# A change to a kernel

A Trainium2 kernel in raw Bass. Each change is traced through the code before it is run; then its result is given, and at the end why.

## The inputs

From the reference program:

~~~python
kernel_name = 'mk_cond_resid_d4_seqx_r8_6dbbe5'
~~~

The reference program's inputs, by name, type and shape:

~~~text
x: float32 [32, 32, 256]
cond_2048: float32 [32, 256]
L0_cond_coupling: float32 [256, 256]
L0_cond_bias: float32 [256]
L1_cond_W_ih: float32 [256, 768]
L1_cond_W_hh: float32 [256, 768]
L1_cond_b_ih: float32 [768]
L1_cond_b_hh: float32 [768]
L3_cond_rms_weight: float32 [256]
L3_cond_Wk: float32 [256, 256]
L3_cond_Wo: float32 [256, 256]
L3_cond_ln_gamma: float32 [256]
L3_cond_ln_beta: float32 [256]
~~~

## The kernel

This version passes the check below.

~~~python
from contextlib import ExitStack
import numpy as np
import concourse.bass as bass
from concourse import mybir
F32 = mybir.dt.float32
BF16 = mybir.dt.bfloat16
F16 = mybir.dt.float16
I32 = mybir.dt.int32
ALU = mybir.AluOpType
ACT = mybir.ActivationFunctionType
AX_X = mybir.AxisListType.X
P = 128
B, T, N = 32, 32, 256
R = N // P
J = 4
W = R * B
TILES = B // 4
FIRST = 3
HALFWAY = 14
PEEL = 3
NBLK = 8
EPS = 1e-6
DT, EPSN, ALPHA, BETA, CLAMP = 0.01, 0.08, 0.7, 0.8, 20.0
C = 0.5 * DT
SHIFT = ALPHA / BETA
def stage_coefficients():
    e = np.eye(5)
    p, q1, q2, q3, q4 = e
    a = EPSN * C
    p2 = p + a * (q1 - BETA * p)
    p3 = p + a * (q2 - BETA * p2)
    p4 = p + 2 * a * (q3 - BETA * p3)
    pn = p + a / 3 * ((q1 - BETA * p) + 2 * (q2 - BETA * p2) + 2 * (q3 - BETA * p3) + (q4 - BETA * p4))
    l3 = q1 - C * p2
    l4 = (q1 - 2 * C * p3) / 2
    lf = (-q1 + q2 + 2 * q3 + q4) / 3 - C / 3 * p4
    return l3, l4, lf, pn
L3C, L4C, LFC, PNC = (tuple(float(v) for v in x) for x in stage_coefficients())
PU = 2 * PNC[4]
K_ID, K_FEAT, K_IND, K_BD, K_HALF, K_END = 0, 128, 130, 162, 178, 182
def constants():
    k = np.zeros((P, K_END), np.float32)
    k[:, K_ID:K_ID + P] = np.eye(P)
    p = np.arange(P)
    for r in range(R):
        k[:, K_FEAT + r] = -(P * r + p)
    k[p, K_IND + (p // T) * NBLK + (p % T) // (T // NBLK)] = 1
    k[p, K_BD + p // NBLK] = 1
    k[:, K_HALF:K_HALF + 4] = -0.5
    bsel = np.zeros((P, P), np.float32)
    for part in range(3):
        for j in range(J):
            for s in range(2):
                bsel[32 * part + 2 * j + s, 32 * j:32 * j + 32] = 1
    return k, bsel
def build(nc, x, cond, cond_t, coup_t, l0_bias, w_ih, w_hh, gate_b, rms_w, wk_t, wo_t, gamma, beta, konst, kbsel, out):
    with ExitStack() as ctx:
        def sb(name, shape, dt=F32):
            return ctx.enter_context(nc.sbuf_tensor(name, shape, dt))
        def ps(name, shape, dt=F32):
            return ctx.enter_context(nc.psum_tensor(name, shape, dt))
        def sem(name):
            return ctx.enter_context(nc.semaphore(name))
        kon = sb("kon", [P, K_END])
        bselw = sb("bselw", [P, P])
        bselb = sb("bselb", [P, P], BF16)
        coup = sb("coup", [P, R, N])
        condT = sb("condT", [P, W])
        x3 = sb("x3", [P, TILES, N])
        xT = sb("xT", [P, T, W])
        drv = sb("drv", [P, T, W])
        drv3 = sb("drv3", [P, T, W])
        lb = sb("lb", [P, R])
        dbias = sb("dbias", [P, 2, R])
        q1raw = sb("q1raw", [P, W])
        q1 = sb("q1", [P, W])
        q2 = sb("q2", [P, W])
        q3 = sb("q3", [P, W])
        q4h = sb("q4h", [P, W])
        pu = sb("pu", [P, W])
        pn = sb("pn", [P, 2, W])
        psum_acc = sb("pacc", [P, 3, W])
        t_full = sb("t_full", [P, W])
        sq = sb("sq", [P, W])
        g3 = sb("g3", [P, W])
        base = sb("base", [P, W])
        gp = sb("gp", [P, 3, W])
        gpf = sb("gpf", [P, W])
        z = sb("z", [P, 3, W])
        zf = sb("zf", [P, W])
        lin3 = sb("lin3", [P, W])
        lin4 = sb("lin4", [P, 2, W])
        linf = sb("linf", [P, 3, W])
        q1f = sb("q1f", [P, W])
        wih = sb("wih", [P, R, J, 192])
        whh = sb("whh", [P, R, J, 192])
        bsrc = sb("bsrc", [8, N])
        bres = sb("bres", [8, N])
        bprt = sb("bprt", [8, N], BF16)
        bmov = sb("bmov", [P, N], BF16)
        x1 = sb("x1", [P, 2, W])
        hT = sb("hT", [P, W])
        hB = sb("hB", [P, W])
        rz = sb("rz", [P, 2, 64])
        zg = sb("zg", [P, 64])
        zc = sb("zc", [P, 64])
        rn = sb("rn", [P, 64])
        pre = sb("pre", [P, 64])
        ng = sb("ng", [P, 64])
        un = sb("un", [P, 64])
        zh = sb("zh", [P, 64])
        x2 = sb("x2", [P, R, B, T])
        gridn = sb("gridn", [P, 64])
        gridx = sb("gridx", [P, 64])
        ixb = sb("ixb", [P, B * N])
        dist = sb("dist", [P, R, N])
        hat = sb("hat", [P, B * R * N])
        wkT = sb("wkT", [P, 2, N])
        woT = sb("woT", [P, 2, N])
        rmsb = sb("rmsb", [P, N])
        qvb = sb("qvb", [P, N])
        qk = sb("qk", [P, N])
        gam = sb("gam", [P, N])
        bet = sb("bet", [P, N])
        x3b = drv[:, :, :].rearrange("p t w -> p (t w)").rearrange("p (g n) -> p g n", g=TILES)
        blk = sb("blk", [P, 2, N])
        blkT = sb("blkT", [P, 2, 2, P])
        junk = sb("junk", [P, 2, 2, N])
        ss = sb("ss", [P, 2])
        ms = sb("ms", [P, 2])
        sc = sb("sc", [P, 2])
        rs = sb("rs", [P, 2])
        score = sb("score", [P, 2, 32])
        soft = sb("soft", [P, 2, 4, 32])
        mx = sb("mx", [P, 2, 3, 4])
        attc = sb("attc", [P, 2, 32])
        attw = sb("attw", [P, 2, 4 * P])
        val = sb("val", [P, 2, N])
        st6 = sb("st6", [P, TILES, 6])
        mv = sb("mv", [P, TILES, 2])
        rstd = sb("rstd", [P, TILES])
        vare = sb("vare", [P, TILES])
        nmean = sb("nmean", [P, TILES])
        nbias = sb("nbias", [P, TILES])
        nrm = xT[:, :, :].rearrange("p t w -> p (t w)").rearrange("p (g n) -> p g n", g=TILES)
        yout = drv3[:, :, :].rearrange("p t w -> p (t w)").rearrange("p (g n) -> p g n", g=TILES)
        p_l0 = ps("p_l0", [P, 512])
        p_gru = [ps(f"p_gru{i}", [P, 512]) for i in range(2)]
        p_x = ps("p_x", [P, 512])
        p_x3 = ps("p_x3", [P, 4, 2, N])
        scratch = nc.dram_tensor("grid_scratch", [B, N], F32, kind="Internal").ap()
        ident = kon[:, K_ID:K_ID + P]
        ld_coup, ld_cond, ld_kon = sem("ld_coup"), sem("ld_cond"), sem("ld_kon")
        ld_grid, ld_ih, ld_hh, ld_bias, ld_att, ld_kb = sem("ld_grid"), sem("ld_ih"), sem("ld_hh"), sem("ld_bias"), sem("ld_att"), sem("ld_kb")
        ld_first, ld_x, ld_ix = sem("ld_first"), sem("ld_x"), sem("ld_ix")
        zeroed, grid_step, grid_ready, grid_out = sem("zeroed"), sem("grid_step"), sem("grid_ready"), sem("grid_out")
        dbias_ready, drv_ready = sem("dbias_ready"), sem("drv_ready")
        part_ready, rest_ready, bias_ready, bias_act, qk_ready = sem("part_ready"), sem("rest_ready"), sem("bias_ready"), sem("bias_act"), sem("qk_ready")
        q_ready, q_kept, clipped, t_ready = sem("q_ready"), sem("q_kept"), sem("clipped"), sem("t_ready")
        sq_ready, g3_ready, base_ready, coupled = sem("sq_ready"), sem("g3_ready"), sem("base_ready"), sem("coupled")
        lin_done, p_ready = sem("lin_done"), sem("p_ready")
        sp2_ready, sp3_ready, sp4_ready, spf_ready = sem("sp2_ready"), sem("sp3_ready"), sem("sp4_ready"), sem("spf_ready")
        z2_ready, z3_ready, z4_ready, zf_ready, q1f_ready, lfa_ready = (
            sem("z2_ready"), sem("z3_ready"), sem("z4_ready"), sem("zf_ready"), sem("q1f_ready"), sem("lfa_ready"))
        x1_ready, x2_ready, x2_last, zh_ready = sem("x1_ready"), sem("x2_ready"), sem("x2_last"), sem("zh_ready")
        gate_psum, rz_ready, zg_ready, zc_ready, n_ready = sem("gate_psum"), sem("rz_ready"), sem("zg_ready"), sem("zc_ready"), sem("n_ready")
        rn_ready, pre_ready, un_ready, hB_ready, hT_ready = (
            sem("rn_ready"), sem("pre_ready"), sem("un_ready"), sem("hB_ready"), sem("hT_ready"))
        dist_ready, hat_ready = sem("dist_ready"), sem("hat_ready")
        x3_psum, x3_act, x3_dve, x3b_ready = sem("x3_psum"), sem("x3_act"), sem("x3_dve"), sem("x3b_ready")
        blk_psum, blk_ready, blkT_psum, blkT_ready = sem("blk_psum"), sem("blk_ready"), sem("blkT_psum"), sem("blkT_ready")
        key_psum, val_psum, val_ready, ss_ready, sc_ready, ms_ready, rs_ready, score_ready = (
            sem("key_psum"), sem("val_psum"), sem("val_ready"), sem("ss_ready"), sem("sc_ready"), sem("ms_ready"),
            sem("rs_ready"), sem("score_ready"))
        soft_step, exp_ready, attw_ready, y_psum = sem("soft_step"), sem("exp_ready"), sem("attw_ready"), sem("y_psum")
        stat_done, mv_ready, var_ready, rstd_ready, nbias_ready, nrm_act, nrm_dve, gam_pool, y_pool, y_dve, stored = (
            sem("stat_done"), sem("mv_ready"), sem("var_ready"), sem("rstd_ready"), sem("nbias_ready"), sem("nrm_act"), sem("nrm_dve"),
            sem("gam_pool"), sem("y_pool"), sem("y_dve"), sem("stored"))
        LIN = ["pa", "l3", "pb", "l4a", "lfb", "l4b", "pc", "lfc", "pd"]
        def lin_count(t, name):
            return len(LIN) * t + LIN.index(name) + 1
        q_of = {1: q1, 2: q2, 3: q3, 4: q4h}
        q_psum = p_x[:, 0:W]
        CUBIC = {1: -C / 3, 2: -C / 3, 3: -C / 3, 4: -2 * C / 9}
        SELF = {1: 1.0, 2: 0.0, 3: 0.0, 4: 2 * LFC[4]}
        SOFT = 7
        block = ctx.enter_context(nc.Block())
        @block.sync
        def _(sp):
            sp.dma_start(coup[:, :, :], coup_t).then_inc(ld_coup, 16)
            sp.dma_start(lb[:, :], l0_bias).then_inc(ld_cond, 16)
            sp.dma_start(xT[:, 0:FIRST, :], x[:, 0:FIRST, :]).then_inc(ld_first, 16)
            sp.dma_start(xT[:, FIRST:T, :], x[:, FIRST:T, :]).then_inc(ld_x, 16)
            sp.dma_start(bsrc[:, :], gate_b).then_inc(ld_bias, 16)
            sp.dma_start(bselw[:, :], kbsel).then_inc(ld_kb, 16)
            sp.dma_start(wih[:, :, :, :], w_ih).then_inc(ld_ih, 16)
            sp.dma_start(whh[:, :, :, :], w_hh).then_inc(ld_hh, 16)
            sp.wait_ge(grid_ready, 1)
            sp.dma_start(scratch.rearrange("b (q f) -> (b q) f", f=64), gridx[:, :]).then_inc(grid_out, 16)
            sp.wait_ge(grid_out, 16)
            flat = scratch.rearrange("b n -> (b n)")
            for h in range(4):
                seg = B * N // 4
                sp.dma_start(ixb[:, seg * h:seg * (h + 1)],
                             flat[seg * h:seg * (h + 1)].partition_broadcast(P)).then_inc(ld_ix, 16)
            sp.dma_start(wkT[:, :, :], wk_t).then_inc(ld_att, 16)
            sp.dma_start(woT[:, :, :], wo_t).then_inc(ld_att, 16)
            sp.dma_start(rmsb[:, :], rms_w.partition_broadcast(P)).then_inc(ld_att, 16)
            sp.dma_start(gam[:, :], gamma.partition_broadcast(P)).then_inc(ld_att, 16)
            sp.dma_start(bet[:, :], beta.partition_broadcast(P)).then_inc(ld_att, 16)
            sp.dma_start(qvb[:, :], cond[1, :].partition_broadcast(P)).then_inc(ld_att, 16)
            for g in (0, 1, 4, 5):
                if g < 2:
                    sp.wait_ge(y_pool, g + 1)
                else:
                    sp.wait_ge(y_dve, g + 1)
                sp.dma_start(out[4 * g:4 * g + 4, :, :].rearrange("b t n -> (b t) n"), yout[:, g, :]).then_inc(stored, 16)
            sp.wait_ge(stored, 16 * TILES)
        @block.scalar
        def _(act):
            act.dma_start(condT[:, :], cond_t).then_inc(ld_cond, 16)
            act.dma_start(kon[:, :], konst).then_inc(ld_kon, 16)
            act.dma_start(gridn[:, :], cond.rearrange("b (q f) -> (b q) f", f=64)).then_inc(ld_grid, 16)
            def scale_p(t, which):
                act.wait_ge(p_ready, t + 1)
                if which == "f":
                    nc.scalar.mul(gpf[:, :], pu[:, :], -PU * LFC[0]).then_inc(spf_ready, 1)
                elif which == 2:
                    nc.scalar.mul(gp[:, 0, :], pu[:, :], PU * C).then_inc(sp2_ready, 1)
                else:
                    nc.scalar.mul(gp[:, 1, :], pu[:, :], -PU * L3C[0]).then_inc(sp3_ready, 1)
                    nc.scalar.mul(gp[:, 2, :], pu[:, :], -PU * L4C[0]).then_inc(sp4_ready, 1)
            def hat_dist(b, r):
                nc.scalar.activation(dist[:, r, :], ixb[:, bass.ds(b * N, N)], ACT.Abs,
                                     bias=kon[:, K_FEAT + r:K_FEAT + r + 1]).then_inc(dist_ready, 1)
            def hat_weight(b, r):
                act.wait_ge(dist_ready, b * R + (r + 1))
                nc.scalar.activation(hat[:, bass.ds(b * R * N + r * N, N)], dist[:, r, :], ACT.Relu,
                                     bias=1.0, scale=-1.0).then_inc(hat_ready, 1)
            def bias_part(n):
                if n == 0:
                    act.wait_ge(zeroed, 2)
                    act.wait_ge(ld_bias, 16)
                    nc.scalar.copy(bmov[0:8, :], bsrc[:, :]).then_inc(part_ready, 1)
                else:
                    act.wait_ge(rest_ready, 1)
                    nc.scalar.copy(bprt[:, :], bres[:, :]).then_inc(part_ready, 1)
                    nc.scalar.copy(bmov[32:40, :], bres[:, :]).then_inc(bias_act, 1)
            def gate_rz(u):
                act.wait_ge(gate_psum, u + 1)
                nc.scalar.activation(rz[:, :, :].rearrange("p g f -> p (g f)"), p_gru[u_parity[0]][:, 64:192],
                                     ACT.Tanh, scale=0.5).then_inc(rz_ready, 1)
                act.wait_ge(rz_ready, u + 1)
                if u + 2 < T:
                    scale_p(u + 2, "f")
                nc.scalar.activation(zg[:, :], rz[:, 1, :], ACT.Copy, bias=0.5, scale=0.5).then_inc(zg_ready, 1)
                nc.scalar.activation(zc[:, :], rz[:, 1, :], ACT.Copy, bias=-0.5, scale=0.5).then_inc(zc_ready, 1)
            def gate_n(u):
                act.wait_ge(pre_ready, u + 1)
                nc.scalar.activation(ng[:, :], pre[:, :], ACT.Tanh).then_inc(n_ready, 1)
            u_parity = [0]
            def step(t, network, gates, hats):
                u_parity[0] = t % 2
                for s in range(1, 5):
                    if network:
                        src = q1raw[:, :] if s == 1 else q_psum
                        scale = 2.0 if s == 4 else 1.0
                        act.wait_ge(q_ready, t * 4 + s)
                        if s > 1:
                            nc.scalar.activation(sq[:, :], src, ACT.Square, scale=scale).then_inc(sq_ready, 1)
                        nc.scalar.activation(t_full[:, :], src, ACT.Tanh, scale=scale).then_inc(t_ready, 1)
                        if s == 1:
                            act.wait_ge(clipped, t + 1)
                            nc.scalar.activation(sq[:, :], q1[:, :], ACT.Square, scale=scale).then_inc(sq_ready, 1)
                    if s == 1:
                        if gates:
                            gate_rz(t - 2)
                        elif network:
                            scale_p(t, "f")
                    if t == 0 and s == 1:
                        bias_part(0)
                    if t == 0 and s == 3:
                        bias_part(1)
                    if s == 4 and t == 0:
                        act.wait_ge(ld_kb, 16)
                        nc.scalar.copy(bselb[:, :], bselw[:, :]).then_inc(bias_act, 1)
                    if s == 2:
                        if gates:
                            gate_n(t - 2)
                        if hats:
                            if t == PEEL:
                                act.wait_ge(ld_ix, 16 * 4)
                            hat_dist(t - PEEL, 0)
                    if s == 3:
                        if hats:
                            hat_weight(t - PEEL, 0)
                            hat_dist(t - PEEL, 1)
                    if s == 4:
                        if hats:
                            hat_weight(t - PEEL, 1)
                        if network and t != T - 1:
                            scale_p(t + 1, 2)
                            scale_p(t + 1, 34)
            scale_p(0, 2)
            scale_p(0, 34)
            for t in range(PEEL):
                step(t, True, t >= 2, False)
            for t in range(PEEL, T):
                step(t, True, True, True)
            def hat_batch(b):
                act.wait_ge(hat_ready, b * R)
                hat_dist(b, 0)
                hat_dist(b, 1)
                hat_weight(b, 0)
                hat_weight(b, 1)
            step(T, False, True, False)
            hat_batch(T - 3)
            act.wait_ge(hat_ready, (T - 2) * R)
            hat_dist(T - 2, 0)
            step(T + 1, False, True, False)
            hat_dist(T - 2, 1)
            hat_weight(T - 2, 0)
            hat_weight(T - 2, 1)
            hat_batch(T - 1)
            def sampled(g):
                act.wait_ge(x3_psum, g + 1)
                nc.scalar.copy(x3[:, g, :], p_x3[:, g % 4, g // 4, :]).then_inc(x3_act, 1)
            def keys(h):
                act.wait_ge(blkT_psum, h + 1)
                nc.scalar.copy(blkT[:, h, :, :].rearrange("p c n -> p (c n)"), p_l0[:, h * N:h * N + N]).then_inc(blkT_ready, 1)
            def squares(h):
                act.wait_ge(key_psum, h + 1)
                nc.scalar.activation(junk[:, h, 0, :], p_gru[h][:, 0:N], ACT.Square, scale=N ** -0.5,
                                     accum_out=ss[:, h:h + 1]).then_inc(ss_ready, 1)
                act.wait_ge(val_psum, h + 1)
                nc.scalar.copy(val[:, h, :], p_gru[1 - h][:, N:2 * N]).then_inc(val_ready, 1)
            def exps(h):
                act.wait_ge(soft_step, SOFT * h + 3)
                nc.scalar.activation(soft[:, h, 2, :], soft[:, h, 1, :], ACT.Exp).then_inc(exp_ready, 1)
            def norms(m):
                act.wait_ge(nbias_ready, m // 2 + 1)
                for g in (2 * m, 2 * m + 1):
                    nc.scalar.activation(nrm[:, g, :], p_x3[:, g % 4, g // 4, :], ACT.Identity, bias=nbias[:, g:g + 1],
                                         scale=rstd[:, g:g + 1]).then_inc(nrm_act, 1)
            def block_sums(h):
                act.wait_ge(blk_psum, h + 1)
                nc.scalar.copy(blk[:, h, :], p_x[:, 0:N]).then_inc(blk_ready, 1)
            sampled(0)
            sampled(2)
            sampled(4)
            block_sums(0)
            keys(0)
            squares(0)
            sampled(6)
            block_sums(1)
            exps(0)
            keys(1)
            squares(1)
            exps(1)
            norms(0)
            norms(2)
            for n, g in enumerate((2, 3, 6, 7)):
                act.wait_ge(y_dve, n + 1)
                act.dma_start(out[4 * g:4 * g + 4, :, :].rearrange("b t n -> (b t) n"), yout[:, g, :]).then_inc(stored, 16)
        @block.tensor
        def _(pe):
            def couple():
                for rm in range(R):
                    for rnn in range(R):
                        for j in range(J):
                            ins = nc.tensor.matmul(p_l0[32 * j:32 * j + 32, 32 * rnn:32 * rnn + 32],
                                                   coup[:, rm, P * rnn + 32 * j:P * rnn + 32 * j + 32], t_full[:, 32 * rm:32 * rm + 32],
                                                   start=rnn == 0 and rm == 0, stop=rm == R - 1, skip_group_check=True)
                return ins
            def gate_bias(par):
                nc.tensor.matmul(p_gru[par][:, 0:N], bselb[:, :], bmov[:, :], start=True, stop=False, skip_group_check=True)
            def gate_x(par, r):
                for j in range(J):
                    nc.tensor.matmul(p_gru[par][32 * j:32 * j + 32, 0:192], x1[:, par, 32 * r:32 * r + 32],
                                     wih[:, r, j, :], start=False, stop=False, skip_group_check=True)
            def gate_h(par, r):
                for j in range(J):
                    ins = nc.tensor.matmul(p_gru[par][32 * j:32 * j + 32, 64:256], hT[:, 32 * r:32 * r + 32],
                                           whh[:, r, j, :], start=False, stop=(r == R - 1),
                                           skip_group_check=True)
                if r == R - 1:
                    ins.then_inc(gate_psum, 1)
            def keep_warm(bank, count):
                for _ in range(count):
                    nc.tensor.matmul(bank, bselb[:, :], bmov[:, :], start=True, stop=True, skip_group_check=True)
            def step(t, network, products, par):
                for s in range(1, 5):
                    if network:
                        pe.wait_ge(t_ready, t * 4 + s)
                        if s > 1:
                            pe.wait_ge(q_kept, t * 3 + (s - 1))
                        couple().then_inc(coupled, 1)
                    if products:
                        if s == 1:
                            gate_bias(par)
                            pe.wait_ge(x1_ready, t)
                            gate_x(par, 0)
                        if s == 2:
                            gate_x(par, 1)
                        if s == 3:
                            pe.wait_ge(hT_ready, t)
                            gate_h(par, 0)
                        if s == 4:
                            gate_h(par, 1)
            pe.wait_ge(ld_coup, 16)
            step(0, True, False, 1)
            pe.wait_ge(bias_ready, 1)
            pe.wait_ge(bias_act, 2)
            pe.wait_ge(ld_ih, 16)
            pe.wait_ge(ld_hh, 16)
            step(1, True, True, 0)
            with pe.Fori(2, T, 2) as t:
                step(t, True, True, 1)
                step(t + 1, True, True, 0)
            step(T, False, True, 1)
            pe.wait_ge(ld_att, 16 * 6)
            pe.wait_ge(q_ready, 4 * T + 1)
            def sample(g):
                pe.wait_ge(hat_ready, (4 * g + 4) * R)
                if g >= 4:
                    pe.wait_ge(x3_dve if g % 2 else x3_act, (g - 4) // 2 + 1)
                for r in range(R):
                    for j in range(J):
                        b = 4 * g + j
                        ins = nc.tensor.matmul(p_x3[32 * j:32 * j + 32, g % 4, g // 4, :], x2[:, r, b, :],
                                               hat[:, (b * R + r) * N:(b * R + r + 1) * N],
                                               start=(r == 0 and g < 4), stop=False, skip_group_check=True)
                    for j in range(J):
                        b = 4 * g + j
                        ins = nc.tensor.matmul(p_x3[32 * j:32 * j + 32, g % 4, g // 4, P * r:P * r + P], x2[:, r, b, :], ident,
                                               start=False, stop=(r == R - 1), skip_group_check=True)
                ins.then_inc(x3_psum, 1)
            def block_sums(h):
                if h == 1:
                    pe.wait_ge(blk_ready, 1)
                for g in range(4 * h, 4 * h + 4):
                    pe.wait_ge(x3_dve if g % 2 else x3_act, g // 2 + 1)
                    j = g % 4
                    ins = nc.tensor.matmul(p_x[32 * j:32 * j + 32, 0:N], kon[:, K_IND:K_IND + 32],
                                           x3[:, g, :], start=True, stop=True, skip_group_check=True)
                ins.then_inc(blk_psum, 1)
            def turn(h):
                pe.wait_ge(blk_ready, h + 1)
                for c in range(2):
                    c0 = (h * 2 + c) * P
                    ins = nc.tensor.transpose(p_l0[:, c0:c0 + P], blk[:, h, P * c:P * c + P], ident)
                ins.then_inc(blkT_psum, 1)
            def keys(h):
                pe.wait_ge(blkT_ready, h + 1)
                if h == 1:
                    pe.wait_ge(val_ready, 1)
                for c in range(2):
                    ins = nc.tensor.matmul(p_gru[h][:, 0:N], blkT[:, h, c, :], wkT[:, c, :], start=(c == 0), stop=(c == 1),
                                           skip_group_check=True)
                ins.then_inc(key_psum, 1)
            def values(h):
                if h == 1:
                    pe.wait_ge(sc_ready, 1)
                for c in range(2):
                    ins = nc.tensor.matmul(p_gru[1 - h][:, N:2 * N], blkT[:, h, c, :], woT[:, c, :], start=(c == 0), stop=(c == 1),
                                           skip_group_check=True)
                ins.then_inc(val_psum, 1)
            def attend(h):
                pe.wait_ge(val_ready, h + 1)
                for g in range(4):
                    if g % 2 == 0:
                        pe.wait_ge(attw_ready, 2 * h + g // 2 + 1)
                    if h == 1:
                        pe.wait_ge(nrm_act if g < 2 else nrm_dve, g % 2 + 1)
                    nc.tensor.matmul(p_x3[:, g, h, :], attw[:, h, P * g:P * g + P], val[:, h, :], start=False, stop=True,
                                     skip_group_check=True).then_inc(y_psum, 1)
            keep_warm(p_x3[:, 3, 0, :], 5)
            pe.wait_ge(ld_kon, 16)
            pe.wait_ge(x2_ready, T - 1)
            pe.wait_ge(x2_last, 1)
            for g in range(5):
                sample(g)
            block_sums(0)
            sample(5)
            turn(0)
            sample(6)
            keys(0)
            values(0)
            sample(7)
            block_sums(1)
            turn(1)
            keep_warm(p_x[:, 0:N], 4)
            keys(1)
            attend(0)
            values(1)
            keep_warm(p_l0[:, 0:N], 12)
            attend(1)
        @block.gpsimd
        def _(pool):
            nc.gpsimd.memset(bmov[:, :], 0.0).then_inc(zeroed, 1)
            nc.gpsimd.memset(score[:, :, :], 0.0).then_inc(zeroed, 1)
            pool.wait_ge(ld_grid, 16)
            nc.gpsimd.tensor_scalar(gridn[:, :], gridn[:, :], 1.0, 0.5 * (N - 1), ALU.add, ALU.mult).then_inc(grid_step, 1)
            pool.wait_ge(grid_step, 1)
            nc.gpsimd.tensor_scalar(gridx[:, :], gridn[:, :], 0.0, float(N - 1), ALU.max, ALU.min).then_inc(grid_ready, 1)
            pool.wait_ge(ld_cond, 32)
            nc.gpsimd.tensor_scalar(pu[:, :], condT[:, :], -SHIFT, 1.0 / PU, ALU.add, ALU.mult).then_inc(p_ready, 1)
            for n, c in enumerate((C, C / 3)):
                ins = nc.gpsimd.tensor_scalar(dbias[:, n, :], lb[:, :], -SHIFT, c, ALU.add, ALU.mult)
            ins.then_inc(dbias_ready, 1)
            pool.wait_ge(dbias_ready, 1)
            pool.wait_ge(ld_first, 16)
            driven = [0]
            def drive(first, last, third):
                c, dst = ((C, drv), (C / 3, drv3))[third]
                for r in range(R):
                    ins = nc.gpsimd.tensor_scalar(dst[:, first:last, 32 * r:32 * r + 32], xT[:, first:last, 32 * r:32 * r + 32],
                                                  c, dbias[:, third, r:r + 1], ALU.mult, ALU.add)
                ins.then_inc(drv_ready, 1)
                driven[0] += 1
                pool.wait_ge(drv_ready, driven[0])
            def bias_rest(source, part, out_ap, signal):
                pool.wait_ge(part_ready, part)
                nc.gpsimd.tensor_tensor(out_ap, source, (bmov[0:8, :], bprt[:, :])[part - 1], ALU.subtract).then_inc(signal, 1)
            def z2(t):
                pool.wait_ge(sp2_ready, t + 1)
                nc.gpsimd.tensor_tensor(z[:, 0:1, :], drv[:, bass.ds(t, 1), :], gp[:, 0:1, :], ALU.subtract).then_inc(z2_ready, 1)
            def step(t, network, inputs, gates):
                if network:
                    pool.wait_ge(sp3_ready, t + 1)
                    nc.gpsimd.tensor_tensor(z[:, 1, :], drv[:, t, :], gp[:, 1, :], ALU.subtract).then_inc(z3_ready, 1)
                pool.wait_ge(clipped, t + 1)
                if inputs:
                    if not network:
                        pool.wait_ge(x2_ready, t - 2)
                    nc.gpsimd.tensor_tensor(x1[:, (t - 1) % 2, :], xT[:, t - 1, :], q1[:, :], ALU.add).then_inc(x1_ready, 1)
                if network:
                    pool.wait_ge(sp4_ready, t + 1)
                    nc.gpsimd.tensor_tensor(z[:, 2, :], drv[:, t, :], gp[:, 2, :], ALU.subtract).then_inc(z4_ready, 1)
                    nc.gpsimd.tensor_scalar(q1f[:, :], q1[:, :], LFC[1], 0.0, ALU.mult, ALU.add).then_inc(q1f_ready, 1)
                    if t == 0:
                        drive(0, FIRST, 1)
                    pool.wait_ge(spf_ready, t + 1)
                    nc.gpsimd.tensor_tensor(zf[:, :], drv3[:, t, :], gpf[:, :], ALU.subtract).then_inc(zf_ready, 1)
                    pool.wait_ge(q1f_ready, t + 1)
                    pool.wait_ge(zf_ready, t + 1)
                    nc.gpsimd.tensor_tensor(linf[:, 0, :], zf[:, :], q1f[:, :], ALU.add).then_inc(lfa_ready, 1)
                if t == 0:
                    bias_rest(bsrc[:, :], 1, bres[:, :], rest_ready)
                    pool.wait_ge(rest_ready, 1)
                    bias_rest(bres[:, :], 2, bmov[64:72, :], bias_ready)
                    pool.wait_ge(bias_ready, 1)
                if gates:
                    keep(t)
                if t == 1:
                    pool.wait_ge(ld_x, 16)
                    drive(FIRST, T, 0)
                elif t in (2, 3):
                    drive((FIRST, HALFWAY)[t - 2], (HALFWAY, T)[t - 2], 1)
                if gates:
                    mix(t)
                if network:
                    pool.wait_ge(lin_done, lin_count(t, "pd"))
                    nc.gpsimd.tensor_scalar(pu[:, :], pn[:, 1, :], (-CLAMP - SHIFT) / PU, (CLAMP - SHIFT) / PU,
                                            ALU.max, ALU.min).then_inc(p_ready, 1)
                    if t != T - 1:
                        z2(t + 1)
            def keep(t):
                pool.wait_ge(zg_ready, t - 1)
                pool.wait_ge(hB_ready, t - 1)
                nc.gpsimd.tensor_tensor(zh[:, :], zg[:, :], hB[:, :], ALU.mult).then_inc(zh_ready, 1)
                if t < T:
                    pool.wait_ge(zc_ready, t - 1)
                    pool.wait_ge(n_ready, t - 1)
                    nc.gpsimd.tensor_tensor(un[:, :], zc[:, :], ng[:, :], ALU.mult).then_inc(un_ready, 1)
            def mix(t):
                pool.wait_ge(hT_ready, t)
                nc.gpsimd.tensor_tensor(x2[:, :, :, bass.ds(t - 2, 1)],
                                        x1[:, t % 2, :].rearrange("p (r b o) -> p r b o", r=R, o=1),
                                        hT[:, :].rearrange("p (r b o) -> p r b o", r=R, o=1), ALU.add).then_inc(x2_ready, 1)
            drive(0, FIRST, 0)
            z2(0)
            for t in range(T + 1):
                step(t, t < T, t >= 1, t >= 2)
            keep(T + 1)
            pool.wait_ge(ld_att, 16 * 6)
            nc.gpsimd.tensor_tensor(qk[:, :], rmsb[:, :], qvb[:, :], ALU.mult).then_inc(qk_ready, 1)
            def shifted(g):
                pool.wait_ge(x3_dve if g % 2 else x3_act, g // 2 + 1)
                nc.gpsimd.tensor_tensor(x3b[:, g, :], x3[:, g, :], bet[:, :], ALU.add).then_inc(x3b_ready, 1)
            def key_rms(h):
                pool.wait_ge(ms_ready, h + 1)
                nc.gpsimd.tensor_tensor(rs[:, h:h + 1], ms[:, h:h + 1], kon[:, K_HALF:K_HALF + 1], ALU.pow).then_inc(rs_ready, 1)
            def deviation(m):
                two = slice(2 * m, 2 * m + 2)
                pool.wait_ge(var_ready, m + 1)
                nc.gpsimd.tensor_tensor(rstd[:, two], vare[:, two], kon[:, K_HALF:K_HALF + 2], ALU.pow).then_inc(rstd_ready, 1)
                if m % 2 == 0:
                    pool.wait_ge(rstd_ready, m + 1)
                    nc.gpsimd.tensor_tensor(nbias[:, two], nmean[:, two], rstd[:, two], ALU.mult).then_inc(nbias_ready, 1)
            def times_gamma(m):
                for g in (2 * m, 2 * m + 1):
                    pool.wait_ge(nrm_act, m + g % 2 + 1)
                    nc.gpsimd.tensor_tensor(nrm[:, g, :], nrm[:, g, :], gam[:, :], ALU.mult).then_inc(gam_pool, 1)
            def plus_shifted(m):
                for g in (2 * m, 2 * m + 1):
                    pool.wait_ge(gam_pool, g + 1)
                    nc.gpsimd.tensor_tensor(yout[:, g, :], nrm[:, g, :], x3b[:, g, :], ALU.add).then_inc(y_pool, 1)
            for g in range(4):
                shifted(g)
            key_rms(0)
            for g in range(4, 8):
                shifted(g)
            key_rms(1)
            deviation(0)
            times_gamma(0)
            deviation(1)
            plus_shifted(0)
            deviation(2)
            deviation(3)
            times_gamma(2)
        @block.vector
        def _(dve):
            dve.wait_ge(ld_cond, 32)
            nc.vector.tensor_copy(q1raw[:, :], condT[:, :]).then_inc(q_ready, 1)
            nc.vector.tensor_copy(q1[:, :], condT[:, :]).then_inc(clipped, 1)
            nc.vector.tensor_copy(hT[:, :], condT[:, :]).then_inc(hT_ready, 1)
            nc.vector.transpose(hB[:, :], condT[:, :]).then_inc(hB_ready, 1)
            def linear(out_ap, in0, scalar, in1):
                nc.vector.scalar_tensor_tensor(out=out_ap, in0=in0, scalar=scalar, in1=in1, op0=ALU.mult,
                                               op1=ALU.add).then_inc(lin_done, 1)
            def cubic(t, s):
                dve.wait_ge(sq_ready, t * 4 + s)
                nc.vector.scalar_tensor_tensor(out=g3[:, :], in0=sq[:, :], scalar=-3.0 + SELF[s] / CUBIC[s], in1=q_of[s][:, :], op0=ALU.add,
                                               op1=ALU.mult).then_inc(g3_ready, 1)
            def base_sum(t, s):
                lin = {1: z[:, 0, :], 2: lin3[:, :], 3: lin4[:, 1, :], 4: linf[:, 2, :]}[s]
                dve.wait_ge(g3_ready, t * 4 + s)
                nc.vector.scalar_tensor_tensor(out=base[:, :], in0=g3[:, :], scalar=CUBIC[s], in1=lin, op0=ALU.mult,
                                               op1=ALU.add).then_inc(base_ready, 1)
            def next_q(t, s):
                dve.wait_ge(base_ready, t * 4 + s)
                dve.wait_ge(coupled, t * 4 + s)
                u = C if s < 4 else C / 3
                dsts = (q1raw[:, :],) if s == 4 else (q_psum, q_of[s + 1][:, :])
                for dst, signal in zip(dsts, (q_ready, q_kept)):
                    nc.vector.scalar_tensor_tensor(out=dst, in0=p_l0[:, 0:W], scalar=u, in1=base[:, :], op0=ALU.mult,
                                                   op1=ALU.add).then_inc(signal, 1)
            def clip(t):
                dve.wait_ge(q_ready, t * 4 + 1)
                nc.vector.tensor_scalar(q1[:, :], q1raw[:, :], -CLAMP, CLAMP, ALU.max, ALU.min).then_inc(clipped, 1)
            def cell_rn(u, par):
                dve.wait_ge(rz_ready, u + 1)
                nc.vector.scalar_tensor_tensor(out=rn[:, :], in0=rz[:, 0, :], scalar=1.0, in1=p_gru[par][:, 192:256],
                                               op0=ALU.add, op1=ALU.mult).then_inc(rn_ready, 1)
            def cell_pre(u, par):
                dve.wait_ge(rn_ready, u + 1)
                nc.vector.scalar_tensor_tensor(out=pre[:, :], in0=rn[:, :], scalar=0.5, in1=p_gru[par][:, 0:64],
                                               op0=ALU.mult, op1=ALU.add).then_inc(pre_ready, 1)
            def cell_un(u):
                dve.wait_ge(n_ready, u + 1)
                nc.vector.scalar_tensor_tensor(out=un[:, :], in0=zg[:, :], scalar=-1.0, in1=ng[:, :], op0=ALU.add,
                                               op1=ALU.mult).then_inc(un_ready, 1)
            def cell_h(u):
                dve.wait_ge(un_ready, u + 1)
                nc.vector.tensor_tensor(hB[:, :], zh[:, :], un[:, :], ALU.subtract).then_inc(hB_ready, 1)
            def cell_t(u):
                dve.wait_ge(hB_ready, u + 2)
                nc.vector.transpose(hT[:, :], hB[:, :]).then_inc(hT_ready, 1)
            def step(t, gates):
                par = t % 2
                if t:
                    clip(t)
                dve.wait_ge(clipped, t + 1)
                dve.wait_ge(p_ready, t + 1)
                linear(psum_acc[:, 0, :], pu[:, :], PU * PNC[0] / PNC[1], q1[:, :])
                cubic(t, 1)
                dve.wait_ge(z3_ready, t + 1)
                linear(lin3[:, :], q1[:, :], L3C[1], z[:, 1, :])
                base_sum(t, 1)
                if gates:
                    cell_rn(t - 2, par)
                next_q(t, 1)
                if gates:
                    cell_pre(t - 2, par)
                dve.wait_ge(q_kept, t * 3 + 1)
                linear(psum_acc[:, 1, :], psum_acc[:, 0, :], PNC[1] / PNC[2], q2[:, :])
                cubic(t, 2)
                dve.wait_ge(z4_ready, t + 1)
                linear(lin4[:, 0, :], q1[:, :], L4C[1], z[:, 2, :])
                base_sum(t, 2)
                dve.wait_ge(lfa_ready, t + 1)
                linear(linf[:, 1, :], q2[:, :], LFC[2], linf[:, 0, :])
                next_q(t, 2)
                if gates:
                    cell_h(t - 2)
                dve.wait_ge(q_kept, t * 3 + 2)
                linear(lin4[:, 1, :], q2[:, :], L4C[2], lin4[:, 0, :])
                cubic(t, 3)
                if gates:
                    cell_t(t - 2)
                base_sum(t, 3)
                linear(psum_acc[:, 2, :], psum_acc[:, 1, :], PNC[2] / PNC[3], q3[:, :])
                next_q(t, 3)
                linear(linf[:, 2, :], q3[:, :], LFC[3], linf[:, 1, :])
                dve.wait_ge(q_kept, t * 3 + 3)
                linear(pn[:, 1, :], psum_acc[:, 2, :], PNC[3] / PU, q4h[:, :])
                cubic(t, 4)
                base_sum(t, 4)
                next_q(t, 4)
            for t in range(T):
                step(t, t >= 2)
            clip(T)
            for k in (T, T + 1):
                cell_rn(k - 2, k % 2)
                cell_pre(k - 2, k % 2)
                cell_un(k - 2)
                dve.wait_ge(zh_ready, k - 1)
                cell_h(k - 2)
                cell_t(k - 2)
            dve.wait_ge(x1_ready, T)
            dve.wait_ge(hT_ready, T + 1)
            nc.vector.tensor_tensor(x2[:, :, :, T - 1:T], x1[:, (T + 1) % 2, :].rearrange("p (r b o) -> p r b o", r=R, o=1),
                                    hT[:, :].rearrange("p (r b o) -> p r b o", r=R, o=1), ALU.add).then_inc(x2_last, 1)
            def sampled(g):
                dve.wait_ge(x3_psum, g + 1)
                nc.vector.tensor_copy(x3[:, g, :], p_x3[:, g % 4, g // 4, :]).then_inc(x3_dve, 1)
            def scores(h):
                dve.wait_ge(ss_ready, h + 1)
                nc.vector.tensor_scalar(ms[:, h:h + 1], ss[:, h:h + 1], EPS, None, ALU.add).then_inc(ms_ready, 1)
                dve.wait_ge(qk_ready, 1)
                nc.vector.tensor_tensor_reduce(out=junk[:, h, 1, :], in0=p_gru[h][:, 0:N], in1=qk[:, :], scale=1.0, scalar=0.0,
                                               op0=ALU.mult, op1=ALU.add, accum_out=sc[:, h:h + 1]).then_inc(sc_ready, 1)
            def scores_end(h):
                dve.wait_ge(zeroed, 2)
                dve.wait_ge(sc_ready, h + 1)
                dve.wait_ge(rs_ready, h + 1)
                nc.vector.tensor_tensor(score[:, h, 0:1], sc[:, h:h + 1], rs[:, h:h + 1], ALU.mult).then_inc(score_ready, 1)
            def four(ap):
                return ap.rearrange("p (b n) -> p b n", n=NBLK)
            def spread(ap):
                return ap.rearrange("p (b o) -> p b o", o=1).broadcast_to([P, 4, NBLK])
            def softmax_max(h):
                base_step = SOFT * h
                dve.wait_ge(score_ready, h + 1)
                nc.vector.transpose(soft[:, h, 0, :], score[:, h, :]).then_inc(soft_step, 1)
                dve.wait_ge(soft_step, base_step + 1)
                nc.vector.tensor_reduce(mx[:, h, 0, :], four(soft[:, h, 0, :]), AX_X, ALU.max).then_inc(soft_step, 1)
                dve.wait_ge(soft_step, base_step + 2)
                nc.vector.tensor_tensor(four(soft[:, h, 1, :]), four(soft[:, h, 0, :]), spread(mx[:, h, 0, :]),
                                        ALU.subtract).then_inc(soft_step, 1)
            def softmax_sum(h):
                base_step = SOFT * h
                dve.wait_ge(exp_ready, h + 1)
                nc.vector.tensor_reduce(mx[:, h, 1, :], four(soft[:, h, 2, :]), AX_X, ALU.add).then_inc(soft_step, 1)
                dve.wait_ge(soft_step, base_step + 4)
                nc.vector.reciprocal(mx[:, h, 2, :], mx[:, h, 1, :]).then_inc(soft_step, 1)
                dve.wait_ge(soft_step, base_step + 5)
                nc.vector.tensor_tensor(four(soft[:, h, 3, :]), four(soft[:, h, 2, :]), spread(mx[:, h, 2, :]),
                                        ALU.mult).then_inc(soft_step, 1)
                dve.wait_ge(soft_step, base_step + 6)
                nc.vector.transpose(attc[:, h, :], soft[:, h, 3, :]).then_inc(soft_step, 1)
                dve.wait_ge(soft_step, base_step + 7)
                for two in range(2):
                    member = kon[:, K_BD + 8 * two:K_BD + 8 * two + 8].rearrange("p (b o) -> p b o", o=1).broadcast_to([P, 8, T])
                    nc.vector.tensor_scalar(attw[:, h, 2 * P * two:2 * P * two + 2 * P].rearrange("p (b t) -> p b t", t=T), member,
                                            attc[:, h, 0:1], None, ALU.mult).then_inc(attw_ready, 1)
            def stats(g):
                dve.wait_ge(y_psum, g + 1)
                nc.vector.bn_stats(st6[:, g, :], p_x3[:, g % 4, g // 4, :]).then_inc(stat_done, 1)
            def moments(m):
                dve.wait_ge(stat_done, 2 * m + 2)
                for g in (2 * m, 2 * m + 1):
                    ins = nc.vector.bn_aggr(mv[:, g, :], st6[:, g, :])
                ins.then_inc(mv_ready, 1)
            def shift(m):
                two = slice(2 * m, 2 * m + 2)
                dve.wait_ge(mv_ready, m + 1)
                if m % 2 == 0:
                    nc.vector.tensor_scalar(nmean[:, two], mv[:, two, 0], -1.0, None, ALU.mult)
                nc.vector.tensor_scalar(vare[:, two], mv[:, two, 1], EPS, None, ALU.add).then_inc(var_ready, 1)
            def centre(m):
                for g in (2 * m, 2 * m + 1):
                    nc.vector.scalar_tensor_tensor(out=nrm[:, g, :], in0=p_x3[:, g % 4, g // 4, :], scalar=mv[:, g, 0:1], in1=gam[:, :],
                                                   op0=ALU.subtract, op1=ALU.mult).then_inc(nrm_dve, 1)
            def finish(g):
                dve.wait_ge(rstd_ready, g // 2 + 1)
                dve.wait_ge(x3b_ready, g + 1)
                dve.wait_ge(nrm_dve, g // 4 * 2 + g % 2 + 1)
                nc.vector.scalar_tensor_tensor(out=yout[:, g, :], in0=nrm[:, g, :], scalar=rstd[:, g:g + 1],
                                               in1=x3b[:, g, :], op0=ALU.mult, op1=ALU.add).then_inc(y_dve, 1)
            def plus_shifted(m):
                for g in (2 * m, 2 * m + 1):
                    dve.wait_ge(x3b_ready, g + 1)
                    dve.wait_ge(gam_pool, g - 1)
                    nc.vector.tensor_tensor(yout[:, g, :], nrm[:, g, :], x3b[:, g, :], ALU.add).then_inc(y_dve, 1)
            sampled(1)
            sampled(3)
            sampled(5)
            scores(0)
            scores_end(0)
            sampled(7)
            softmax_max(0)
            softmax_sum(0)
            scores(1)
            stats(0)
            stats(1)
            scores_end(1)
            softmax_max(1)
            moments(0)
            shift(0)
            stats(2)
            softmax_sum(1)
            stats(3)
            moments(1)
            shift(1)
            centre(1)
            stats(4)
            stats(5)
            stats(6)
            moments(2)
            stats(7)
            shift(2)
            finish(2)
            moments(3)
            finish(3)
            shift(3)
            centre(3)
            finish(6)
            finish(7)
            plus_shifted(2)
def rows_on_partitions(w):
    return w.reshape(R, P, -1).transpose(1, 0, 2)
def gate_weights(w, gates):
    blocks = w.reshape(R, P, 3, R, J, 32)[:, :, gates]
    return blocks.transpose(1, 0, 4, 2, 3, 5).reshape(P, R, J, 192)
def gate_biases(b_ih, b_hh):
    bi = b_ih.reshape(3, R, J, 32).transpose(2, 0, 1, 3)
    bh = b_hh.reshape(3, R, J, 32).transpose(2, 0, 1, 3)
    rows = np.zeros((J, 2, 4, R, 32), np.float32)
    rows[:, 0, 0] = bi[:, 2]
    rows[:, 0, 1:3] = bi[:, 0:2]
    rows[:, 1, 1:4] = bh
    return rows.reshape(8, N)
def laid_out(i):
    konst, bsel = constants()
    return [
        ("x", i["x"].reshape(B, T, R, P).transpose(3, 1, 2, 0).reshape(P, T, W)),
        ("cond", i["cond_2048"]),
        ("cond_t", i["cond_2048"].reshape(B, R, P).transpose(2, 1, 0).reshape(P, W)),
        ("coup_t", rows_on_partitions(i["L0_cond_coupling"].T)),
        ("l0_bias", i["L0_cond_bias"].reshape(R, P).T),
        ("w_ih", gate_weights(i["L1_cond_W_ih"], [2, 0, 1])),
        ("w_hh", gate_weights(i["L1_cond_W_hh"], [0, 1, 2])),
        ("gate_b", gate_biases(i["L1_cond_b_ih"], i["L1_cond_b_hh"])),
        ("rms_w", i["L3_cond_rms_weight"]),
        ("wk_t", rows_on_partitions(i["L3_cond_Wk"].T)),
        ("wo_t", rows_on_partitions(i["L3_cond_Wo"].T)),
        ("gamma", i["L3_cond_ln_gamma"]),
        ("beta", i["L3_cond_ln_beta"]),
        ("const_tables", konst),
        ("const_bias_rows", bsel),
    ]
def kernel(**inputs):
    import concourse.bacc as _bacc
    from concourse.bass_utils import run_bass_kernel_spmd as _run
    nc = _bacc.Bacc("TRN2", target_bir_lowering=False, num_devices=1)
    arrays, args = {}, []
    for name, a in laid_out({n: np.asarray(a) for n, a in inputs.items()}):
        arrays[f"in_{name}_dram"] = a = np.ascontiguousarray(a)
        args.append(nc.dram_tensor(f"in_{name}_dram", a.shape, mybir.dt.from_np(a.dtype), kind="ExternalInput").ap())
    res = nc.dram_tensor("out_0_dram", (B, T, N), F32, kind="ExternalOutput").ap()
    build(nc, *args, res)
    r = _run(nc, [arrays], core_ids=[0])
    return r.results[0]["out_0_dram"]
~~~

## The check

Each version is built for the chip and then run in the instruction-level simulator with its race detector on. The run must end, and the outputs must be finite and agree with the reference within bounds. A version can fail by a data race, a semaphore race, a deadlock, NaN or inf, wrong values, a read of memory that it has not written, or a refusal by the build. The simulator fills memory that was never written with NaN and refuses most reads of bytes that still belong to an earlier tile.

## Change 1, to the kernel above

~~~diff
--- before.py
+++ after.py
@@ -273,6 +273,8 @@
                             act.wait_ge(clipped, t + 1)
                             nc.scalar.activation(sq[:, :], q1[:, :], ACT.Square, scale=scale).then_inc(sq_ready, 1)
                     if s == 1:
+                        if network:
+                            scale_p(t, 34)
                         if gates:
                             gate_rz(t - 2)
                         elif network:
@@ -300,9 +302,7 @@
                             hat_weight(t - PEEL, 1)
                         if network and t != T - 1:
                             scale_p(t + 1, 2)
-                            scale_p(t + 1, 34)
             scale_p(0, 2)
-            scale_p(0, 34)
             for t in range(PEEL):
                 step(t, True, t >= 2, False)
             for t in range(PEEL, T):
@@ -675,12 +675,13 @@
                 dve.wait_ge(p_ready, t + 1)
                 linear(psum_acc[:, 0, :], pu[:, :], PU * PNC[0] / PNC[1], q1[:, :])
                 cubic(t, 1)
-                dve.wait_ge(z3_ready, t + 1)
-                linear(lin3[:, :], q1[:, :], L3C[1], z[:, 1, :])
+                dve.wait_ge(z2_ready, t + 1)
                 base_sum(t, 1)
                 if gates:
                     cell_rn(t - 2, par)
                 next_q(t, 1)
+                dve.wait_ge(z3_ready, t + 1)
+                linear(lin3[:, :], q1[:, :], L3C[1], z[:, 1, :])
                 if gates:
                     cell_pre(t - 2, par)
                 dve.wait_ge(q_kept, t * 3 + 1)
~~~

### Trace

1. Hunks in order.
- ACT `step`: at s == 1, `if network: scale_p(t, 34)` is added after the second `sq` write and before `gate_rz`/`scale_p(t, "f")`. It touches `pu`, `gp[:,1]`, `gp[:,2]`, `p_ready`, `sp3_ready`, `sp4_ready`.
- ACT: `scale_p(t + 1, 34)` at s == 4 and the prologue `scale_p(0, 34)` are removed.
- DVE `step`: the `z3_ready` wait and the `lin3` write move behind `next_q(t, 1)`, and a `z2_ready` wait stands before `base_sum(t, 1)`.

2. Counts. Old: one call in the prologue for t=0, then t+1 for t=0..30, making 32. New: one per network step, t=0..31, making 32; `step(T, False, ...)` adds none. Pool waits `sp3_ready, t + 1` and `sp4_ready, t + 1`: 1 at t=0, 17 at t=16, 32 at t=31. Each increment arrives in step t, so the counts agree.

3. Does the later write of `gp[:,1:3]` collide with Pool reads? `scale_p` waits `p_ready, t + 1`. For t=5 that is 6, raised by Pool's `pu` write at the end of its step 4, after z3(4) and z4(4). DVE's `lin3`(4) and `lin4`(4) consumed `z3_ready`/`z4_ready` before "pd" of step 4, and Pool waited `lin_done` 45 before writing `pu`. The reads had therefore completed by semaphore, not merely by issue order.

4. Is `pu` overwritten while ACT still reads it? Pool's next `pu` write is at the end of step t, after it waited `sp3_ready`, `sp4_ready` and `spf_ready` at t+1. The reader for sp2 is closed by `z2`. DVE's "pa" read is closed by `lin_done` reaching 9t+9.

5. Does `base_sum(t, 1)` still find `z[:, 0, :]`? Formerly `z3_ready` covered it indirectly. Now `dve.wait_ge(z2_ready, t + 1)` does: z2(0) in the prologue gives 1, z2(t+1) at the end of Pool step t gives t+2, and the last is z2(31), giving 32. The next overwrite, z2(t+1), follows Pool's wait on `lin_done` 9t+9, and DVE has consumed `base_ready` 4t+1 before that.

6. What else hung on the early `z3_ready` wait? Between its old and new places DVE runs `base_sum`, `cell_rn` and `next_q(t,1)`. These write `base`, `rn`, `q_psum` and `q2`. Pool reads none of them. ACT reads `q_psum`, whose rewrite waits `coupled`, which follows PE's wait on `t_ready`; at s == 1 ACT's earlier reads of it belong to step t-1 and precede its own `t_ready` 4t+1. `clip(t)` overwrites `q1` before either position, and is guarded by `lfa_ready` t, which follows Pool's x1 and q1f reads.

7. Does the moved `lin3` reach `base_sum(t, 2)` in time? The Trainium skill warns that a same-engine VectorE read after write is unsafe without a semaphore or an intervening operation. After `lin3` come "pb", `cubic(t, 2)` and "l4a", and `base_sum(t, 2)` waits `g3_ready` 4t+2, raised by the cubic that was issued after `lin3`. Other operations intervene and a later DVE completion is awaited. The inputs: `q1` is stable until clip(t+1), and `z[:,1]` is guarded by `z3_ready` t+1 and rewritten only after 9t+9.

8. `lin_done` order: "pa", then "l3", then "pb" as before, nine per step; "pd" is still the ninth, so Pool's 9, 153 (t=16) and 288 stand. `pn[:, 1, :]` is written by it.

9. Could a cycle arise? Middle trip t=5: ACT waits `q_ready` 21 (DVE's end of step 4), issues tanh, waits `clipped` 6, squares, then `p_ready` 6, already consumed by `scale_p(5, 2)` in step 4. Pool gets `sp3_ready` 6 and issues z3. DVE needs `p_ready` 6, `sq_ready` 21, `z2_ready` 6, then `rz_ready` 4; ACT's `gate_rz(3)` needs `gate_psum` 4 from PE step 4. DVE then needs `coupled` 21, after `t_ready` 21, then `z3_ready`. `gate_n(3)` waits `pre_ready` 4, behind that z3 wait; ACT has already issued sp3 at s == 1. No arrow returns.

10. First trip: `scale_p(0, 34)` now sits behind `q_ready` 1 and `clipped` 1, both from copies that need only `ld_cond` 32. It precedes `bias_part(0)`, whose `zeroed` comes from Pool's first memsets. Pool reaches `drive(0, FIRST, 1)` and `lfa_ready` before `bias_rest`, so ACT's `rest_ready` wait at s == 3 is fed. Last trip, t=31: s == 4 skips its sp2, and s == 1 supplied sp3/sp4 at 32.

11. Legality and PSUM: the operands and engines are unchanged, and no new PSUM access exists. `cell_pre` reads `p_gru` behind `rn_ready`, hence `rz_ready`.

12. The riskiest access is `base_sum(t, 1)` reading `z[:, 0, :]` without the z3 wait, closed by `dve.wait_ge(z2_ready, t + 1)`. The late `lin3` is closed by the `g3_ready` wait. The arithmetic is unaltered, so a pass is expected.

Verdict before the run: it passes the check (chance of passing: 94 in 100).

### Result

The version passed the check. It also gave the right result on a Trainium2 chip.

## Why change 1 passed

A near version read memory that it had not written, or went out of bounds:

~~~text
RuntimeError: Attempt to read data for sbuf tensor z (id: 31) accessed memory that's uninitialized
~~~

From that version to this one:

~~~diff
--- before.py
+++ after.py
@@ -676,4 +676,5 @@
                 linear(psum_acc[:, 0, :], pu[:, :], PU * PNC[0] / PNC[1], q1[:, :])
                 cubic(t, 1)
+                dve.wait_ge(z2_ready, t + 1)
                 base_sum(t, 1)
                 if gates:
~~~

The riskiest spot is `base_sum(t, 1)`, which reads `z[:, 0, :]`. Pool's `z2(t)` writes those bytes. Formerly `dve.wait_ge(z3_ready, t + 1)` stood before `base_sum`. It covered the read indirectly, because Pool issues `z2(t)` before z3 of step t on its own queue. The change moves that wait and the `lin3` write behind `next_q(t, 1)`, so the direct `dve.wait_ge(z2_ready, t + 1)` now keeps the read right. `z2(0)` in the prologue gives 1, and `z2(t + 1)` at the end of Pool's step t gives t + 2, so each wait is met by its own write.

The near version differs only in lacking that line. There `base_sum(t, 1)` waits on `g3_ready` alone, and that chain needs nothing from `z2`. Pool's `z2(0)` comes after `drive(0, FIRST, 0)`, behind the `ld_first` wait, so DVE likely read at t = 0 first. The message names tensor `z` and uninitialized memory, but not the instruction; `base_sum(0, 1)` is the likely reader. The deciding rule comes from the code and the message: a read of what another engine writes, with no barrier between, needs a wait on a semaphore that its writer's completion precedes.

The late `lin3` reaches `base_sum(t, 2)` behind `g3_ready` 4t + 2, which a later DVE instruction raises.

The trace in hindsight. The forecast was right, and step 5 decided it: it found that `z3_ready` had covered `z[:, 0, :]` and that the `z2_ready` wait replaces it, with correct counts (1, t + 2, last 32).

Step 6 holds too: its list of what DVE writes there, `base`, `rn`, `q_psum` and `q2`, is complete, and Pool reads none of them. 

The other counts hold: 32 calls, `lin_done` 9, 153 and 288, `q_ready` 21, `rz_ready` 4. Step 9's doubt about a cycle and step 7's about the late `lin3` are settled for the simulator by its pass; the chip run also gave the right result.

To carry over. When a wait is moved later on a consumer's queue, list every earlier write that it covered indirectly through the producer's order, and check that each read left in front of it is still covered by another wait or a barrier, the first trip included.
